# A change to a kernel

A Trainium2 kernel in raw Bass. Each change is traced through the code before it is run; then its result is given, and at the end why.

## The inputs

From the reference program:

~~~python
kernel_name = 'mk_recurrent_d1_jaxref_r8_94d95e'
~~~

The reference program's inputs, by name, type and shape:

~~~text
L0_attn_x: float32 [4, 512, 256]
L0_attn_Wq: float32 [256, 2048]
L0_attn_Wk: float32 [256, 512]
L0_attn_Wv: float32 [256, 512]
L0_attn_Wo: float32 [2048, 256]
L0_ffn_gate_w: float32 [16, 256]
L0_ffn_w_gate_up: float32 [16, 256, 352]
L0_ffn_w_down: float32 [16, 176, 256]
L0_ffn_shared_gate_up: float32 [256, 704]
L0_ffn_shared_down: float32 [352, 256]
~~~

## The kernel

This version passes the check below. Parts that the changes do not touch are left out, as marked.

~~~python
from contextlib import ExitStack
import concourse.bass as bass
from concourse import mybir
F32 = mybir.dt.float32
F16 = mybir.dt.float16
BF16 = mybir.dt.bfloat16
U32 = mybir.dt.uint32
ACT = mybir.ActivationFunctionType
ALU = mybir.AluOpType
AX = mybir.AxisListType
P = 128
B, S, D = 4, 512, 256
KC = D // P
TOK = B * S
NT = TOK // P
# ... lines 16 to 18 left out
NG = B * NKV
E_ROUTED, INTER, TOP_K = 16, 176, 2
# ... lines 21 to 29 left out
R_TILES = (TOP_K * TOK + E_ROUTED * (P - 1)) // P
R_TILES = -(-R_TILES // 4) * 4
TAGS = 4
DX = D + TAGS
# ... lines 34 to 39 left out
FILLS = 4
GROUP = 4
# ... lines 42 to 60 left out
ITEMS_TILE = ["q0", "v", "q1", "o0", "k", "o1", "q2", "o2", "q3", "o3", "tile"]
# ... lines 62 to 64 left out
SCATTER_FROM, LOOP_FROM, LOOP_TO, LATE = 8, 9, 13, NG - 2
ROT = ["q0", "q1", "k", "q2", "q3"]
ROT_BUF = {"q0": 0, "q1": 1, "q2": 0, "k": 2, "q3": 1}
ROT_BUF_PROLOGUE = {**ROT_BUF, "q2": 2}
EARLY_ITEMS = [ITEMS_FIRST, ITEMS_G0, ITEMS_X1, ITEMS_X2, ITEMS_X3, ITEMS_LOOP, ITEMS_RANK, ITEMS_LOOP, ITEMS_TILE]
X_BATCH = {2: 1, 3: 2, 4: 3}
# ... lines 71 to 74 left out
class Round:
    def __init__(self, i, kind="loop"):
        self.i, self.kind = i, kind
        self.first, self.last, self.prologue = kind == "first", kind == "last", kind == "prologue"
        self.early = i if isinstance(i, int) and 0 <= i < LOOP_FROM else None
# ... lines 80 to 93 left out
    def item(self, name):
        return self.base + self.items.index(name) + 1
    def bank(self, name):
        return (self.odd + self.items.index(name)) % 2
# ... lines 98 to 120 left out
        self.after = like - ROUTED_END - FIRST_PAIR if like >= ROUTED_END else -GROUPS
# ... lines 122 to 140 left out
    def ring(self, of, back=0):
# ... lines 142 to 153 left out
def build(nc, x, wq, wk, wv, wo, gate_t, w_gate_up, w_down, shared_gu, shared_down, rope, ident, mask, iota, tri, rows, digits, out):
    with ExitStack() as ctx:
        def sb(name, shape, dt):
            return ctx.enter_context(nc.sbuf_tensor(name, shape, dt))
        def sem(name):
            return ctx.enter_context(nc.semaphore(name))
# ... lines 160 to 164 left out
        ones_b = sb("ones_b", [P, P], BF16)
        iota_f = sb("iota_f", [P, R_TILES], F32)
        digit = sb("digit", [P, R_TILES // GROUP + 1], F32)
# ... lines 168 to 175 stand in the diff
        xn_t = s_sb[:].rearrange("p (t d) -> p t d", d=D)
        xnT = [sb("xnT_hi", [P, KC * TOK], F16), sb("xnT_lo", [P, KC * TOK], BF16)]
        stats = sb("stats", [P, NT, 6], F32)
        mv = sb("mv", [P, NT, 2], F32)
        rstd = sb("rstd", [P, NT], F32)
        var = sb("var", [P, NT], F32)
# ... lines 182 to 187 stand in the diff
        top = sb("top", [P, NT, 8], F32)
        topi = sb("topi", [P, NT, 8], U32)
        topf = sb("topf", [P, NT, 2], F32)
        sel_both = sb("sel", [P, TOP_K, NT, E_ROUTED], F32)
        sel = [sel_both[:, n] for n in range(TOP_K)]
# ... lines 193 to 202 left out
        compare = sb("compare", [P, R_TILES * E_ROUTED], F32)
        count = compare[:, E_ROUTED * E_ROUTED:E_ROUTED * (E_ROUTED + NT)].rearrange("p (e t) -> p e t", t=NT)
        mask_f, tri_f = compare[:, 0:P], compare[:, P:2 * P]
        slot_u = sb("slot_u", [P, NT * TOP_K], U32)
        slot_to = sb("slot_to", [P, NT, TOP_K], F32)
        tiles = sb("tiles", [P, E_ROUTED], F32)
        tiles_to = sb("tiles_to", [P, E_ROUTED], F32)
# ... lines 210 to 215 stand in the diff
        tile_w = compare[:, R_TILES:2 * R_TILES]
        row_u = sb("row_u", [P, R_TILES], U32)
        NSTG, SCOLS = 6, 1024
        stage = sb("stage", [P, NSTG * SCOLS], F32)
        ERING = 5
        shared_s = [sb("shared_hi", [P, SHARED_W], F16), sb("shared_lo", [P, SHARED_W], BF16)]
        ARENA = 102400
        arena = sb("arena", [P, ARENA // 4], F32)
        taken = [0]
# ... lines 225 to 233 left out
        rot_from = taken[0]
        rot_a = [carve(S, F32) for _ in range(3)]
        rot_b = [carve(S, F32) for _ in range(3)]
        early_free = taken[0]
        qT, kT, v_s = split(GH * S), split(S), split(S)
# ... lines 239 to 247 stand in the diff
        xT_from = taken[0]
        xT = [split(KC * P) for _ in range(4)]
        xT_all = [arena[:, xT_from + r * KC * P:xT_from + (r + 1) * KC * P].bitcast(BF16) for r in range(4)]
        ys = carve(4 * D, F32).rearrange("p (r d) -> p r d", r=4)
# ... lines 252 to 261 left out
        waited = sb("waited", [P, 2, len(SCORE_UNITS)], F32)
# ... lines 263 to 267 left out
        ys_dram = nc.dram_tensor("ys_dram", ((TOP_K * NT + R_TILES) * P, D), F32).ap()
        bank = [ctx.enter_context(nc.psum_tensor(f"bank{n}", [P, 512], F32)) for n in range(8)]
        score_bank, pt_bank, o_bank, misc_bank = bank[0:3], bank[3:5], bank[5], bank[6:8]
# ... lines 271 to 274 left out
        const_cast, zeroed, filled, fill_out, mask_zero = sem("const_cast"), sem("zeroed"), sem("filled"), sem("fill_out"), sem("mask_zero")
        w_hi, w_lo = sem("w_hi"), sem("w_lo")
        var_ready, rooted = sem("var_ready"), sem("rooted")
# ... lines 278 to 284 left out
        aggregated, newton, rows_hi, rows_lo, rows_zero, xnT_in = sem("aggregated"), sem("newton"), sem("rows_hi"), sem("rows_lo"), sem("rows_zero"), sem("xnT_in")
        passed_known, meta_read = sem("passed_known"), sem("meta_read")
        slots_ready, tile_known = sem("slots_ready"), sem("tile_known")
# ... lines 288 to 292 left out
        misc_ps, misc_free = sem("misc_ps"), sem("misc_free")
# ... lines 294 to 316 left out
            return stage[:, n % NSTG * SCOLS:(n % NSTG + 1) * SCOLS]
        X_TILES = (slice(0, QT), slice(QT, 2 * QT), slice(2 * QT, NT))
# ... lines 319 to 324 stand in the diff
            return row_t[:, t, 0:D // 2].bitcast(F16), row_t[:, t, D // 2:D].bitcast(BF16)
        def o_cols(rd, j):
# ... lines 327 to 338 left out
        over = compare[:, 0:E_ROUTED * E_ROUTED].rearrange("p (e m) -> p e m", m=E_ROUTED)
# ... lines 340 to 350 left out
        def _(sp):
            x_t, x_at = x.rearrange("b (t p) d -> p (b t) d", p=P), xn_t
            def load_weights(n):
# ... lines 354 to 360 left out
                if n >= NSTG:
                    sp.wait_ge(w_lo, n - NSTG + 1)
                sp.dma_start(w_stage(n).rearrange("p (c n) -> p c n", n=host.shape[2]), host).then_inc(stage_in[n % NSTG], 16)
            def load_x(g):
                sp.dma_start(x_at[:, X_TILES[g]], x_t[:, X_TILES[g]]).then_inc(x_in[g], 16)
            load_x(0)
            sp.dma_start(ident_f[:], ident).then_inc(ident_in, 16)
            load_weights(0)
            load_weights(1)
            sp.dma_start(tab[:], rope.rearrange("a p s -> p a s")).then_inc(tab_in, 16)
# ... lines 371 to 373 left out
            for dst, host in ((mask_f, mask), (tri_f, tri), (iota_f[:], iota), (row_id[:], rows), (digit[:], digits)):
                sp.dma_start(dst, host).then_inc(const_in, 16)
            load_x(2)
            for n in range(W_FIRST, N_CHUNKS - 2):
                load_weights(n)
# ... lines 379 to 385 stand in the diff
            for half in range(E_SHARED):
                for c in range(KC):
                    at = SHARED_AT + half * WG + c * GU
                    sp.dma_start(stage[:, at:at + GU].rearrange("p (w n) -> p w n", w=2),
# ... lines 390 to 394 left out
            sp.dma_start(stage[0:SHARED_ROWS[-1], at + full * D:at + (full + 1) * D], shared_down[full * P:, :]).then_inc(shared_in, 16)
            for e in range(E_ROUTED):
                if e == ERING - E_SHARED:
                    sp.wait_ge(shared_w, 2)
                if e >= ERING:
                    sp.wait_ge(expert_low, e - ERING + 1)
# ... lines 401 to 405 left out
                if e == ERING - 1:
                    sp.wait_ge(scattered, SCATTERED)
                    sp.dma_start(meta[:], xs_tiles[:, :, D:DX]).then_inc(meta_in, 16)
            def load_rows(m, k):
                host = xs_dram[bass.ds(m * P, P), 0:D].bitcast(BF16)
                sp.dma_start_transpose(xT_all[k].rearrange("p (c t) -> p c t", t=P), host).then_inc(xs_in[k], 16)
            sp.wait_ge(misc_free, ATTENTION_ITEMS)
            for m in range(4):
                load_rows(m, m)
            with sp.Fori(1, R_TILES // 4) as r:
                for k in range(4):
                    sp.wait_ge(gu_ps, r * 4 + (SH_FIRST + k - 3))
                    load_rows(r * 4 + k, k)
            sp.wait_ge(expert_low, E_ROUTED)
            sp.dma_start(x_back, x_t).then_inc(x_again, 16)
            sp.wait_ge(down_ps, SH_TILES + R_TILES)
            for n in range(4):
                sp.wait_ge(ys_out[n], 16 * (R_TILES // 4))
            ys_t = ys_dram[0:TOP_K * TOK, :].rearrange("(t p k) d -> p t k d", p=P, k=TOP_K)
            for g in range(GROUPS):
                t = slice(g * BACK, (g + 1) * BACK)
                sp.dma_start(back[:, t], ys_t[:, t]).then_inc(back_in[g], 16)
            out_t = out.rearrange("b (t p) d -> p (b t) d", p=P)
            for g in range(GROUPS):
                sp.wait_ge(summed, g + 1)
                t = slice(g * BACK, (g + 1) * BACK)
                sp.dma_start(out_t[:, t], s_sb[:, t.start * D:t.stop * D].rearrange("p (t d) -> p t d", d=D)).then_inc(stored, 16)
            sp.wait_ge(stored, 16 * GROUPS)
        @block.gpsimd
        def _(pool):
            pool.memset(fill, 0.0).then_inc(zeroed, 1)
            pool.memset(ones_b[:], 1.0).then_inc(zeroed, 1)
            pool.memset(mask_b[:, 0:S - P], 0.0).then_inc(mask_zero, 1)
            def weights_lo(n):
                hi, lo = w_split(n)
# ... lines 441 to 449 stand in the diff
            def rotate_sum(name, item):
                buf = ROT_BUF[name]
                pool.wait_ge(misc_free, item)
                pool.tensor_tensor(rot_a[buf], rot_a[buf], rot_b[buf], ALU.add).then_inc(rot_add, 1)
            def rotate_lo(name, count, bufs=ROT_BUF):
                buf = bufs[name]
# ... lines 456 to 458 left out
                pool.tensor_tensor(dst, rot_a[buf], hi, ALU.subtract).then_inc(rot_lo, 1)
# ... lines 460 to 466 left out
            rotate_lo("q0", PROLOGUE.rot("q0"))
            rotate_sum("q1", PROLOGUE.item("q1"))
            weights_lo(3)
            rotate_lo("q1", PROLOGUE.rot("q1"))
            divide(0, 0)
# ... lines 472 to 478 stand in the diff
                    ins = pool.tensor_tensor(shared_s[1][rows_, to], stage[rows_, at], shared_s[0][rows_, to], ALU.subtract)
                ins.then_inc(shared_w, 1)
# ... lines 481 to 485 left out
            def split_lo(b):
                hi, lo = row_halves(token_tiles(b))
                pool.wait_ge(rows_hi, b + 1)
                pool.tensor_tensor(lo, xn_t[:, token_tiles(b), :], hi, ALU.subtract).then_inc(rows_lo, 1)
            def clear_sum(b):
                pool.wait_ge(rows_lo, b + 1)
# ... lines 492 to 497 stand in the diff
                pool.tensor_tensor(r, inv, inv, ALU.mult).then_inc(newton, 1)
                pool.wait_ge(newton, 1)
                pool.tensor_tensor(r, r, v, ALU.mult).then_inc(newton, 1)
                pool.wait_ge(newton, 2)
                pool.tensor_scalar(r, r, -0.5, 1.5, ALU.mult, ALU.add).then_inc(newton, 1)
                pool.wait_ge(newton, 3)
                pool.tensor_tensor(inv, inv, r, ALU.mult).then_inc(newton, 1)
                pool.wait_ge(newton, 4)
                pool.tensor_tensor(shift[:, LATER], mv[:, LATER, 0], inv, ALU.mult).then_inc(newton, 1)
                pool.wait_ge(newton, 5)
                pool.tensor_scalar(shift[:, LATER], shift[:, LATER], -1.0, None, ALU.mult).then_inc(scaled, 1)
            def scatter(t, n):
                pool.indirect_dma_start(xs_dram, bass.IndirectOffsetOnAxis(slot_u[:, bass.ds(t * TOP_K + n, 1)], 0),
                                        row_sb[:, bass.ds(t * DX, DX)], None).then_inc(scattered, 16)
            def tag_slots():
                pool.wait_ge(slots_ready, 1)
                pool.tensor_scalar(row_t[:, :, D + 3], slot_to[:, :, 1], 1.0, None, ALU.add).then_inc(slot_tagged, 1)
            def passed_tiles():
                pool.wait_ge(tiles_known, 1)
                pool.tensor_scalar(passed[:], tiles_to[:], digit[:, R_TILES // GROUP:R_TILES // GROUP + 1], None, ALU.is_le).then_inc(passed_known, 1)
            def read_tags():
                pool.wait_ge(meta_in, 16)
                pool.tensor_tensor(second, meta[:, :, 3], own_slot, ALU.subtract).then_inc(meta_read, 1)
                pool.wait_ge(meta_read, 1)
                pool.tensor_scalar(second, second, 0.0, None, ALU.is_equal)
                pool.tensor_tensor(tile_w, meta[:, :, 1], meta[:, :, 0], ALU.subtract).then_inc(meta_read, 1)
                pool.wait_ge(meta_read, 2)
                pool.tensor_tensor(tile_w, tile_w, second, ALU.mult).then_inc(meta_read, 1)
                pool.wait_ge(meta_read, 3)
                pool.tensor_tensor(tile_w, tile_w, meta[:, :, 0], ALU.add)
                pool.tensor_tensor(second, second, meta[:, :, 2], ALU.add).then_inc(meta_read, 1)
            def shift_logits():
                pool.wait_ge(topped, QT)
                pool.tensor_tensor(prob[:], logit[:], top[:, :, 0:1].to_broadcast(TE), ALU.subtract).then_inc(rt_shift, 1)
# ... lines 532 to 538 left out
            def select():
                pool.wait_ge(selected, 1)
                pool.tensor_tensor(sel_b[:].rearrange("p (t e) -> p t e", e=E_ROUTED), sel[0], sel[1], ALU.add).then_inc(chosen, 1)
# ... lines 542 to 546 left out
            def rank_sums():
                pool.wait_ge(scanned, 1)
                pool.tensor_tensor(count, total[:], count, ALU.subtract).then_inc(offset_ready, 1)
                pool.wait_ge(offset_ready, 1)
                pool.tensor_tensor(slot[:], slot[:], count.rearrange("p e t -> p t e"), ALU.add).then_inc(offset_ready, 1)
            def tag():
# ... lines 553 to 560 left out
                pool.tensor_tensor(held[:], ends[:, 1:E_ROUTED + 1], ends[:, 0:E_ROUTED], ALU.subtract).then_inc(held_ready, 1)
                pool.wait_ge(held_ready, 1)
                pool.tensor_tensor(over, held[:].rearrange("p (e o) -> p e o", o=1).to_broadcast(EM),
                                   steps128[:].rearrange("p (o m) -> p o m", o=1).to_broadcast(EM), ALU.subtract).then_inc(over_ready, 1)
            def slots():
                pool.wait_ge(tiles_known, 1)
                pool.tensor_tensor(offset[:], tiles_to[:], tiles[:], ALU.subtract).then_inc(offset_ready, 1)
                pool.wait_ge(offset_ready, 3)
                pool.tensor_scalar(offset[:], offset[:], float(P), None, ALU.mult).then_inc(offset_ready, 1)
# ... lines 570 to 654 left out
        def _(act):
            act.dma_start(gate_f[:], gate_t.rearrange("(c p) e -> p c e", p=P)).then_inc(gate_in, 16)
            act.wait_ge(gate_in, 16)
            act.copy(gate_s[0][:], gate_f[:].rearrange("p c e -> p (c e)")).then_inc(const_cast, 1)
            def weights_hi(n):
                act.wait_ge(stage_in[n % NSTG], 16 * (n // NSTG + 1))
                act.copy(w_split(n)[0], w_stage(n)).then_inc(w_hi, 1)
# ... lines 662 to 666 left out
            def split_hi(b):
# ... lines 668 to 671 left out
                act.copy(row_halves(token_tiles(b))[0], xn_t[:, token_tiles(b), :]).then_inc(rows_hi, 1)
            def xnT_hi_part(b, c, ps):
                act.copy(xnT[0][:, c * TOK + b * S:c * TOK + (b + 1) * S], ps).then_inc(xnT_hi, 1)
            def x_item_in(rd, c):
                b = X_BATCH[rd.early]
                name = f"x{b}{c}"
                at = c * TOK + b * S
                ps = misc_bank[rd.bank(name)][:]
# ... lines 680 to 685 stand in the diff
                act.wait_ge(xnT_ps, c + 1)
                xnT_hi_part(0, c, xnT_bank[c][:])
            act.wait_ge(ident_in, 16)
            act.copy(ident_h[:], ident_f[:])
            act.copy(ident_b[:], ident_f[:]).then_inc(const_cast, 1)
            weights_hi(2)
            weights_hi(3)
            def rotate_hi(name, count, bufs=ROT_BUF):
                act.wait_ge(rot_add, count)
                dst = kT[0] if name == "k" else qT[0][:, int(name[1]) * S:(int(name[1]) + 1) * S]
                act.copy(dst, rot_a[bufs[name]]).then_inc(rot_hi, 1)
            def value_hi(rd):
                act.wait_ge(misc_ps, rd.item("v"))
                act.copy(v_s[0], misc_bank[rd.bank("v")][:]).then_inc(v_hi, 1)
            def exponentials(h, par, units=(0, 1, 2)):
                for u in units:
                    unit = SCORE_UNITS[u]
                    act.wait_ge(maxed, h * 3 + u + 1)
                    for qt, col in unit:
                        n = (qt + 1) * P
                        ins = act.activation(probs[par][:, P_AT[qt]:P_AT[qt] + n], score_bank[u][:, col:col + n], ACT.Exp, scale=-1.0,
                                             bias=nmax[:, par, qt:qt + 1], accum_out=rsum[:, par, qt:qt + 1])
                    ins.then_inc(exped, 1)
            def probs_hi(h, j, units):
                for u in units:
# ... lines 711 to 716 stand in the diff
            def output_hi(rd, j):
                act.wait_ge(pv, rd.head(j) + 1)
                act.copy(oT[0][:, o_cols(rd, j)], o_bank[:]).then_inc(o_hi, 1)
            rotate_hi("k", PROLOGUE.rot("k"))
            act.wait_ge(const_in, 16 * 5)
            act.copy(mask_b[:, S - P:S], mask_f).then_inc(const_cast, 1)
            act.copy(tri_b[:], tri_f).then_inc(const_cast, 1)
            act.copy(digit_b[:], digit[:, 0:R_TILES // GROUP]).then_inc(const_cast, 1)
# ... lines 725 to 729 left out
            def expert_hi_part(e):
# ... lines 731 to 733 left out
                if e == AHEAD:
                    act.wait_ge(misc_free, ATTENTION_ITEMS)
# ... lines 736 to 738 left out
            def shared_hi_part(half):
                act.wait_ge(shared_in, 16 * (KC * E_SHARED + 2))
                for rows_, to, at in shared_parts(half):
                    ins = act.copy(shared_s[0][rows_, to], stage[rows_, at])
                ins.then_inc(shared_hi, 1)
            def round_(rd):
                for j in range(GH - 1):
                    h, par = rd.head(j + 1), (j + 1) % 2
# ... lines 747 to 754 stand in the diff
                        if rd.first:
                            probs_hi(rd.head(j), j, (0, 1))
                        exponentials(h, par)
                        if not rd.first:
# ... lines 759 to 782 left out
                    if rd.early in X_BATCH and j > 0:
                        x_item_in(rd, j - 1)
                    if rd.early in (2, 3) and j > 0:
# ... lines 786 to 791 stand in the diff
                        expert_hi_part(1)
                        expert_hi_part(2)
# ... lines 794 to 823 left out
            def step(st):
# ... lines 825 to 833 left out
                if st.y and st.routed(LAG):
# ... lines 835 to 838 left out
                    act.activation(ys[:, st.ring(4, LAG), :], y_bank[st.parity(LAG)][:, 0:D], ACT.Copy,
                                   scale=tile_w[:, bass.ds(m, 1)]).then_inc(ys_ready, 1)
                if st.like == SH_FIRST - 2:
                    act.wait_ge(meta_read, 4)
                    act.copy(row_u[:], second).then_inc(rows_known, 1)
# ... lines 844 to 858 left out
        def _(dve):
            chain = [0]
            def then(ins):
                chain[0] += 1
                ins.then_inc(rt, 1)
                dve.wait_ge(rt, chain[0])
            dve.wait_ge(const_cast, 1)
            dve.tensor_tensor(gate_s[1][:], gate_f[:].rearrange("p c e -> p (c e)"), gate_s[0][:], ALU.subtract).then_inc(gate_lo, 1)
# ... lines 867 to 876 left out
            def first_roots():
                t = token_tiles(0)
                v, r, inv = var[:, t], root[:, t], rstd[:, t]
                dve.wait_ge(aggregated, 2)
# ... lines 881 to 886 stand in the diff
                then(dve.tensor_tensor(inv, inv, r, ALU.mult))
            def later_roots():
                dve.wait_ge(aggregated, 2 * QT)
                dve.tensor_scalar(var[:, LATER], mv[:, LATER, 1], EPS, None, ALU.add).then_inc(var_ready, 1)
            def normalise_first():
                for t in range(QT):
                    dve.tensor_scalar(xn_t[:, t, :], xn_t[:, t, :], mv[:, t, 0:1], rstd[:, t:t + 1],
                                      ALU.subtract, ALU.mult).then_inc(xn_first, 1)
            def xnT_lo_part(b, c, ps):
# ... lines 896 to 901 stand in the diff
            normalise_first()
            for c in range(KC):
                xnT_lo_part(0, c, xnT_bank[c][:]).then_inc(xnT_lo, 1)
            def top_values(b):
                for t in range(NT)[token_tiles(b)]:
# ... lines 907 to 913 left out
            def compare_indices():
                dve.wait_ge(differ, 1)
                dve.tensor_scalar(sel_both[:], pick_both[:], 0.0, None, ALU.is_equal).then_inc(selected, 1)
            def sum_probs():
                dve.wait_ge(rt_exp, 1)
                dve.tensor_reduce(zsum[:], prob[:], AX.X, ALU.add).then_inc(rt_sum, 1)
            def sum_weights():
                dve.wait_ge(weighed, 1)
                for n in range(TOP_K):
                    dve.tensor_reduce(weight[:, n, :], pick[n], AX.X, ALU.add)
                dve.wait_ge(rt_sum, 1)
                dve.reciprocal(zsum[:], zsum[:]).then_inc(rt_sum, 1)
            def ranks_out(rd):
# ... lines 927 to 932 stand in the diff
                dve.wait_ge(copied, 1)
                flat = count.rearrange("p e t -> p (e t)")
                dve.tensor_tensor_scan(total[:].rearrange("p e t -> p (e t)"), flat, flat, 0.0, ALU.add, ALU.max).then_inc(scanned, 1)
            def place(part):
# ... lines 937 to 939 left out
                if part == 1:
                    dve.wait_ge(placed, 1)
                    dve.tensor_reduce(tiles[:], over, AX.X, ALU.add).then_inc(placed, 1)
                if part == 2:
                    dve.wait_ge(placed, 2)
                    dve.tensor_tensor_scan(tiles_to[:], tiles[:], tiles[:], 0.0, ALU.add, ALU.max).then_inc(tiles_known, 1)
                if part == 3:
                    dve.wait_ge(to_sum, 1)
                    for n in range(TOP_K):
                        ins = dve.tensor_reduce(slot_to[:, :, n], pick[n], AX.X, ALU.add)
                    ins.then_inc(slots_ready, 1)
# ... lines 951 to 967 stand in the diff
                dve.tensor_tensor(rot_b[buf][0:half, :], ps[half:DH, :], tab[half:DH, sin, :], ALU.mult)
                dve.tensor_tensor(rot_b[buf][half:DH, :], ps[0:half, :], tab[0:half, sin, :], ALU.mult).then_inc(misc_free, 1)
            def value_lo(rd):
                dve.wait_ge(v_hi, rd.i + 1)
                dve.tensor_tensor(v_s[1], misc_bank[rd.bank("v")][:], v_s[0], ALU.subtract).then_inc(misc_free, 1)
            def row_max(h, par, units=(0, 1, 2)):
                for u in units:
                    unit = SCORE_UNITS[u]
                    dve.wait_ge(scores, h * 3 + u + 1)
                    dve.memset(waited[:, par, u:u + 1], 0.0)
# ... lines 978 to 982 left out
            def invert_sums(h, par):
                dve.wait_ge(exped, h * 3 + 3)
                dve.reciprocal(rinv[:, par, :], rsum[:, par, :]).then_inc(inverted, 1)
            def probs_lo(h, j, units):
                for u in units:
                    at, cols = PT_UNIT_COLS[u]
                    dve.wait_ge(pt_hi, h * 3 + u + 1)
                    dve.tensor_tensor(pT[j % 2][1][:, at:at + cols], pt_bank[(3 * j + u) % 2][:, 0:cols], pT[j % 2][0][:, at:at + cols],
                                      ALU.subtract).then_inc(pt_lo, 1)
            def output_lo(rd, j):
                dve.wait_ge(o_hi, rd.head(j) + 1)
                cols = o_cols(rd, j)
                dve.tensor_tensor(oT[1][:, cols], o_bank[:], oT[0][:, cols], ALU.subtract).then_inc(o_lo, 1)
            def add_projection(rd, q):
                at = ((rd.i - 1) // NKV) * (QT * D) + q * D
                dve.wait_ge(misc_ps, rd.item(f"o{q}"))
                dve.wait_ge(misc_free, rd.item(f"o{q}") - 4)
                dve.tensor_tensor(s_sb[:, bass.ds(at, D)], misc_bank[rd.bank(f"o{q}")][:, 0:D], s_sb[:, bass.ds(at, D)],
                                  ALU.add).then_inc(misc_free, 1)
# ... lines 1002 to 1004 left out
            def first_sum(name):
                buf = ROT_BUF_PROLOGUE[name]
                dve.wait_ge(misc_free, PROLOGUE.item(name))
# ... lines 1008 to 1013 left out
            dve.wait_ge(mask_zero, 1)
# ... lines 1015 to 1017 left out
            def logits(rd, b):
                item = rd.item(f"g{b}")
                dve.wait_ge(misc_ps, item)
                dve.tensor_copy(logit[:, b * QT:(b + 1) * QT, :],
                                misc_bank[rd.bank(f"g{b}")][:, 0:QT * E_ROUTED].rearrange("p (t e) -> p t e", e=E_ROUTED)).then_inc(misc_free, 1)
            def routing(rd, at):
# ... lines 1024 to 1030 left out
                if rd.early in (1, 3, 4) and at in (1, 2):
                    b = LOGITS_AT[rd.early, 0]
                    dve.wait_ge(misc_free, rd.item(f"g{b}"))
                    (top_values, top_indices)[at - 1](b)
                if rd.early == 5 and at == 0:
                    dve.wait_ge(misc_free, rd.base)
# ... lines 1037 to 1050 left out
                    place(3)
            def round_(rd):
                i = rd.i
# ... lines 1054 to 1063 stand in the diff
                    h, par = rd.head(j + 1), (j + 1) % 2
# ... lines 1065 to 1070 stand in the diff
                            first_rope("q3", PROLOGUE.rot("q1"))
                            probs_lo(rd.head(j), j, (0, 1))
                        routing(rd, 0)
                        rope("q0", (h, par))
                        if not rd.first:
                            probs_lo(rd.head(j), j, (0, 1))
                        if not rd.first:
                            output_lo(rd, -1)
# ... lines 1079 to 1085 stand in the diff
                            dve.wait_ge(rows_zero, 4)
                        if not rd.first:
                            add_projection(rd, j - 1)
                    probs_lo(rd.head(j), j, (2,))
                    if (rd.early, j) in LOGITS_AT:
                        logits(rd, LOGITS_AT[rd.early, j])
                    if rd.early == 6 and j == 0:
# ... lines 1093 to 1099 stand in the diff
                routing(rd, 3)
                if not rd.last:
                    row_max(rd.head(GH), 0)
                output_lo(rd, 2)
                rope("q3", None if rd.last else (rd.head(GH), 0))
# ... lines 1105 to 1126 left out
            def add_pair(g):
                t = ffn_rows(g)
                dve.wait_ge(back_in[g], 16)
                dve.tensor_tensor(back[:, t, 0, :], back[:, t, 0, :], back[:, t, 1, :], ALU.add).then_inc(pair_sum, 1)
            def add_shared(g):
# ... lines 1132 to 1135 left out
                dve.tensor_tensor(y, y, back[:, t, 0, :], ALU.add).then_inc(ffn_sum, 1)
# ... lines 1137 to 1173 left out
        def _(pe):
            def transpose_x_item(rd, c):
                b = X_BATCH[rd.early]
                name = f"x{b}{c}"
                ps = misc_bank[rd.bank(name)][:]
                pe.wait_ge(rows_lo, b + 1)
                pe.wait_ge(misc_free, rd.item(name) - 2)
# ... lines 1181 to 1192 left out
            def router(rd, b):
                pe.wait_ge(gate_lo, 1)
                pe.wait_ge(xnT_in, KC * b)
                pe.wait_ge(misc_free, rd.item(f"g{b}") - 2)
                ps = misc_bank[rd.bank(f"g{b}")]
# ... lines 1198 to 1205 left out
            def rank(rd):
                pe.wait_ge(chosen, 1)
                pe.wait_ge(zeroed, 2)
                pe.wait_ge(misc_free, rd.item("rank") - 2)
                ps, n = misc_bank[rd.bank("rank")], NT * E_ROUTED
                pe.matmul(ps[:, 0:n], tri_b[:], sel_b[:], start=True, stop=True)
# ... lines 1212 to 1222 stand in the diff
                b, g = i // NKV, i % NKV
                if not (rd.prologue and item <= 2):
                    pe.wait_ge(misc_free, item - 2)
                tokens = [t[:, bass.ds(b * S, TOK + S)] for t in xnT]
# ... lines 1227 to 1235 left out
            def project_values(rd):
                i, item, ps = rd.i, rd.item("v"), misc_bank[rd.bank("v")]
                b, g = i // NKV, i % NKV
                pe.wait_ge(misc_free, item - 2)
# ... lines 1240 to 1287 left out
            def project_out(rd, q):
                i, item, ps = rd.i - 1, rd.item(f"o{q}"), misc_bank[rd.bank(f"o{q}")]
# ... lines 1290 to 1381 left out
            def step(st):
# ... lines 1383 to 1415 left out
                if st.y:
# ... lines 1417 to 1421 left out
                    elif ROUTED_END <= st.like - LAG < ROUTED_END + 2 * E_SHARED:
                        pe.wait_ge(ys_ready, R_TILES - 1 + st.tile(LAG) - SH_TILES)
# ... lines 1424 to 1437 left out
def kernel(**inputs):
# ... lines 1439 to 1445 left out
    cos = np.cos(np.concatenate([freqs, freqs], -1)).astype(np.float64)
    sin = np.sin(np.concatenate([freqs, freqs], -1)).astype(np.float64)
    scale = (pos.astype(np.float64) + 32.0) / 64.0
    xs = np.stack([np.repeat(scale[:, None], half, 1), np.repeat(1.0 / scale[:, None], half, 1)], -1).reshape(S, DH)
    sgn = np.concatenate([-np.ones(half), np.ones(half)])
    qs, ks = xs / np.sqrt(DH), 1.0 / xs
    tables = [cos * qs, np.roll(sin * sgn * qs, -half, 1), cos * ks, np.roll(sin * sgn * ks, -half, 1)]
# ... lines 1453 to 1459 stand in the diff
    place = tile - GROUP * group + LAG
    digits = np.where((place >= 0) & (place < GROUP + LAG) & (tile < R_TILES), float(E_ROUTED) ** np.clip(place, 0, GROUP + LAG - 1), 0.0)
    arrays = {
        "x": inputs["L0_attn_x"], "wq": inputs["L0_attn_Wq"], "wk": inputs["L0_attn_Wk"], "wv": inputs["L0_attn_Wv"],
        "wo": inputs["L0_attn_Wo"], "gate_t": np.asarray(inputs["L0_ffn_gate_w"]).T, "w_gate_up": inputs["L0_ffn_w_gate_up"],
# ... lines 1465 to 1467 left out
        "iota": np.tile(np.arange(R_TILES, dtype=np.float32), (P, 1)), "tri": np.triu(np.ones((P, P), np.float32), 1),
# ... lines 1469 to 1476 left out
~~~

## The check

Each version is built for the chip and then run in the instruction-level simulator with its race detector on. The run must end, and the outputs must be finite and agree with the reference within bounds. A version can fail by a data race, a semaphore race, a deadlock, NaN or inf, wrong values, a read of memory that it has not written, or a refusal by the build. The simulator fills memory that was never written with NaN and refuses most reads of bytes that still belong to an earlier tile. The race detector takes semaphore waits and drains, with what follows from them, as order. Queue order serves between TensorE's matmuls and transposes, except in the row-tile case below; on another engine it does not order a compute instruction's write after an earlier compute instruction's read, whatever the distance. It also counts as data races, when nothing orders them, two engines on one PSUM bank and 32-partition quadrant, reads included; two matmuls from different row tiles of one tiling mode into one bank and quadrant; and two Pool instructions in which different Q7 cores both read or both write the same 16 partitions, the cores being counted from each operand's start partition. A wait on an engine's compute instruction covers its earlier compute instructions. Most reads of SBUF or PSUM bytes last written under another tensor's name are refused, padding included.

## Change 1, to the kernel above

~~~diff
--- before.py
+++ after.py
@@ -168,8 +168,8 @@
         digit_b = sb("digit_b", [P, R_TILES // GROUP], BF16)
         tab = sb("tab", [P, 4, S], F32)
         s_sb = sb("s_sb", [P, NT * D], F32)
-        row_id = sb("row_id", [P, NT + R_TILES // FILLS + R_TILES], F32)
-        own_slot = row_id[:, NT + R_TILES // FILLS:]
+        row_id = sb("row_id", [P, NT + 1 + R_TILES], F32)
+        own_slot = row_id[:, NT + 1:]
         row_sb = sb("row_sb", [P, NT * DX], F32)
         row_t = row_sb[:].rearrange("p (t d) -> p t d", d=DX)
         y_sb = row_sb[:, 0:NT * D]
@@ -182,6 +182,8 @@
         root = sb("root", [P, NT], F32)
         shift = root
         power = sb("power", [P, NT], F32)
+        x_seen = sb("x_seen", [P, 1], F32)
+        warm = sb("warm", [P, 1], F32)
         gate_f = sb("gate_f", [P, KC, E_ROUTED], F32)
         gate_s = [sb("gate_hi", [P, KC * E_ROUTED], F16), sb("gate_lo", [P, KC * E_ROUTED], BF16)]
         logit = sb("logit", [P, NT, E_ROUTED], F32)
@@ -210,6 +212,8 @@
         offset = sb("offset", [P, E_ROUTED], F32)
         slot = logit
         passed = sb("passed", [P, E_ROUTED], BF16)
+        tile_e = sb("tile_e", [P, 1], F32)
+        tile_b = sb("tile_b", [P, 1], BF16)
         group_u = sb("group_u", [1, R_TILES // GROUP], U32)
         meta = sb("meta", [P, R_TILES, TAGS], F32)
         second = compare[:, 0:R_TILES]
@@ -239,9 +243,7 @@
         wo_s = split(NH * D)
         probs = [carve(PCOLS, F32) for _ in range(2)]
         pT = [split(PCOLS) for _ in range(2)]
-        fill_at = taken[0]
         oT = split(2 * GH * S)
-        fill = arena[:, fill_at:fill_at + R_TILES // FILLS * DX].rearrange("p (t d) -> p t d", d=DX)
         taken[0] = 0
         expert_at = carve(E_ROUTED * WE, F32)
         expert_s = [expert_at.bitcast(F16), expert_at.bitcast(BF16)]
@@ -319,6 +321,8 @@
         LATER = slice(QT, NT)
         FILL_TILES = R_TILES // FILLS
         SCATTERED = 16 * TOP_K * NT
+        fill = compare[:, 2 * P:2 * P + DX]
+        fill_rows = fill.rearrange("p (o d) -> p o d", o=1).to_broadcast([P, FILL_TILES, DX])
         def token_tiles(b):
             return slice(b * QT, (b + 1) * QT)
         def row_halves(t):
@@ -379,7 +383,7 @@
             sp.wait_ge(filled, 1)
             xs_tiles = xs_dram.rearrange("(t p) d -> p t d", p=P)
             for c in range(FILLS):
-                sp.dma_start(xs_tiles[:, c * FILL_TILES:(c + 1) * FILL_TILES], fill).then_inc(fill_out, 16)
+                sp.dma_start(xs_tiles[:, c * FILL_TILES:(c + 1) * FILL_TILES], fill_rows).then_inc(fill_out, 16)
             for n in range(N_CHUNKS - 2, N_CHUNKS):
                 load_weights(n)
             sp.wait_ge(w_lo, N_CHUNKS)
@@ -441,9 +445,6 @@
                 pool.wait_ge(w_hi, n + 1)
                 pool.tensor_tensor(lo, w_stage(n), hi, ALU.subtract).then_inc(w_lo, 1)
             pool.memset(power[:], -0.5).then_inc(mask_zero, 1)
-            pool.wait_ge(mask_zero, 2)
-            pool.wait_ge(var_ready, 1)
-            pool.tensor_tensor(rstd[:, token_tiles(0)], var[:, token_tiles(0)], power[:, token_tiles(0)], ALU.pow).then_inc(rooted, 1)
             pool.wait_ge(xn_first, QT)
             for n in range(W_EARLY):
                 weights_lo(n)
@@ -472,7 +473,7 @@
             rotate_lo("q2", PROLOGUE.rot("q2"), ROT_BUF_PROLOGUE)
             pool.wait_ge(const_in, 16 * 5)
             pool.wait_ge(zeroed, 1)
-            pool.tensor_copy(fill[:, :, D + 2], row_id[:, NT:NT + FILL_TILES]).then_inc(filled, 1)
+            pool.tensor_copy(fill[:, D + 2:D + 3], row_id[:, NT:NT + 1]).then_inc(filled, 1)
             def shared_lo(half):
                 pool.wait_ge(shared_hi, half + 1)
                 for rows_, to, at in shared_parts(half):
@@ -492,6 +493,7 @@
                 pool.memset(s_sb[:, b * QT * D:(b + 1) * QT * D], 0.0).then_inc(rows_zero, 1)
             def refine_roots():
                 v, r, inv = var[:, LATER], root[:, LATER], rstd[:, LATER]
+                pool.wait_ge(mask_zero, 2)
                 pool.wait_ge(var_ready, 2)
                 pool.tensor_tensor(inv, v, power[:, LATER], ALU.pow).then_inc(rooted, 1)
                 pool.wait_ge(rooted, 2)
@@ -680,6 +682,9 @@
                 act.wait_ge(misc_ps, rd.item(name))
                 act.copy(xnT[0][:, at:at + S], ps.bitcast(F16)[:, 0:S])
                 act.copy(xnT[1][:, at:at + S], ps.bitcast(BF16)[:, S:2 * S]).then_inc(xnT_in, 1)
+            act.wait_ge(var_ready, 1)
+            act.activation(root[:, token_tiles(0)], var[:, token_tiles(0)], ACT.Sqrt).then_inc(rooted, 1)
+            act.activation(warm[:], gate_f[:, 0, 0:1], ACT.Exp, scale=0.0)
             weights_hi(0)
             weights_hi(1)
             for c in range(KC):
@@ -711,6 +716,11 @@
                     at, cols = PT_UNIT_COLS[u]
                     act.wait_ge(pt_ps, h * 3 + u + 1)
                     act.copy(pT[j % 2][0][:, at:at + cols], pt_bank[(3 * j + u) % 2][:, 0:cols]).then_inc(pt_hi, 1)
+            def count_passed():
+                act.wait_ge(passed_known, 1)
+                act.activation(passed[:, 0:E_ROUTED - 1], passed[:, 0:E_ROUTED - 1], ACT.Copy, accum_out=tile_e[:]).then_inc(tile_known, 1)
+                act.wait_ge(tile_known, 1)
+                act.copy(tile_b[:], tile_e[:]).then_inc(tile_known, 1)
             def slots_in():
                 act.wait_ge(slots_ready, 1)
                 act.copy(slot_u[:], slot_to[:].rearrange("p t n -> p (t n)")).then_inc(slots_out, 1)
@@ -747,8 +757,6 @@
                     if rd.early == 5 and j == 2:
                         act.wait_ge(rt_shift, 1)
                         act.activation(prob[:], prob[:], ACT.Exp).then_inc(rt_exp, 1)
-                    if rd.first and j == 2:
-                        act.wait_ge(fill_out, 16 * FILLS)
                     if j == 2:
                         output_hi(rd, 0)
                     if j == 0:
@@ -786,6 +794,8 @@
                         normalise(rd.early, j - 1)
                     if rd.early == SCATTER_FROM and j == 0:
                         slots_in()
+                    if rd.early == SCATTER_FROM and j == 2:
+                        count_passed()
                     if rd.late and j == 1:
                         shared_hi_part(1)
                     if rd.last and j == 1:
@@ -881,6 +891,7 @@
                 then(dve.tensor_scalar(v, mv[:, t, 1], EPS, None, ALU.add))
                 dve.sem_inc(var_ready, 1)
                 dve.wait_ge(rooted, 1)
+                then(dve.reciprocal(inv, r))
                 then(dve.tensor_tensor(r, inv, inv, ALU.mult))
                 then(dve.tensor_tensor(r, r, v, ALU.mult))
                 then(dve.tensor_scalar(r, r, -0.5, 1.5, ALU.mult, ALU.add))
@@ -896,6 +907,10 @@
                 at = c * TOK + b * S
                 dve.wait_ge(xnT_hi, b * KC + c + 1)
                 return dve.tensor_tensor(xnT[1][:, at:at + S], ps, xnT[0][:, at:at + S], ALU.subtract)
+            def free_x(rd, c):
+                if rd.early in X_BATCH:
+                    dve.wait_ge(xnT_in, KC * (X_BATCH[rd.early] - 1) + c + 1)
+                    dve.memset(x_seen[:], 0.0).then_inc(misc_free, 1)
             statistics(0)
             aggregates(0)
             first_roots()
@@ -927,6 +942,7 @@
                 rank_bank = misc_bank[rd.bank("rank")]
                 dve.wait_ge(misc_ps, rd.item("rank"))
                 dve.wait_ge(indexed, QT)
+                dve.wait_ge(fill_out, 16 * FILLS)
                 dve.tensor_copy(count, rank_bank[:, NT * E_ROUTED:2 * NT * E_ROUTED].rearrange("p (t e) -> p e t", e=E_ROUTED)).then_inc(copied, 1)
                 dve.tensor_copy(slot[:], rank_bank[:, 0:NT * E_ROUTED].rearrange("p (t e) -> p t e", e=E_ROUTED)).then_inc(misc_free, 1)
             def scan_counts():
@@ -951,17 +967,13 @@
             def tile_groups(rd):
                 dve.wait_ge(misc_ps, rd.item("tile"))
                 dve.tensor_copy(group_u[:], misc_bank[rd.bank("tile")][0:1, 0:R_TILES // GROUP]).then_inc(misc_free, 1)
-            def rotate_products(name, item, bank_n, freed, inverted_head=None, bufs=ROT_BUF, copied_x=None):
+            def rotate_products(name, item, bank_n, freed, inverted_head=None, bufs=ROT_BUF):
                 ps, buf = misc_bank[bank_n], bufs[name]
                 cos, sin = (2, 3) if name == "k" else (0, 1)
                 dve.wait_ge(misc_ps, item)
                 if freed is not None:
                     dve.wait_ge(rot_lo, freed)
-                if copied_x is not None:
-                    dve.wait_ge(xnT_in, copied_x)
-                ins = dve.tensor_tensor(rot_a[buf], ps[:], tab[:, cos, :], ALU.mult)
-                if copied_x is not None:
-                    ins.then_inc(misc_free, 1)
+                dve.tensor_tensor(rot_a[buf], ps[:], tab[:, cos, :], ALU.mult)
                 half = DH // 2
                 if inverted_head is not None:
                     invert_sums(*inverted_head)
@@ -1054,10 +1066,9 @@
                 freed = {"q0": i * 5 + 4, "q1": i * 5 + 5, "k": i * 5 + 3, "q2": i * 5 + 6, "q3": i * 5 + 7}
                 if rd.first:
                     freed["q0"], freed["k"] = PROLOGUE.rot("q0"), PROLOGUE.rot("q2")
-                def rope(name, inverted_head=None, x_half=None):
+                def rope(name, inverted_head=None):
                     if not rd.last:
-                        copied_x = KC * (X_BATCH[rd.early] - 1) + x_half + 1 if rd.early in X_BATCH and x_half is not None else None
-                        rotate_products(name, rd.item(name), rd.bank(name), freed[name], inverted_head, copied_x=copied_x)
+                        rotate_products(name, rd.item(name), rd.bank(name), freed[name], inverted_head)
                     elif inverted_head is not None:
                         invert_sums(*inverted_head)
                 for j in range(GH - 1):
@@ -1065,6 +1076,7 @@
                     if j == 2:
                         routing(rd, 1)
                         output_lo(rd, 0)
+                        free_x(rd, 0)
                     row_max(h, par)
                     if j == 0:
                         if rd.first:
@@ -1079,7 +1091,7 @@
                         value_lo(rd)
                     else:
                         probs_lo(rd.head(j), j, (0, 1))
-                        rope(("q0", "q1", "k")[j], (h, par), 0 if j == 2 else None)
+                        rope(("q0", "q1", "k")[j], (h, par))
                         if rd.early == 1 and j == 1:
                             dve.wait_ge(rows_zero, 1)
                         if rd.early == 5 and j == 1:
@@ -1093,7 +1105,8 @@
                         ranks_out(rd)
                 routing(rd, 2)
                 output_lo(rd, 1)
-                rope("q2", None, 1)
+                free_x(rd, 1)
+                rope("q2")
                 if not rd.first:
                     add_projection(rd, 2)
                 probs_lo(rd.head(3), 3, (0, 1))
@@ -1212,11 +1225,10 @@
                 pe.matmul(ps[:, n:2 * n], ones_b[:], sel_b[:], start=True, stop=True).then_inc(misc_ps, 1)
             def group_tiles(rd):
                 pe.wait_ge(const_cast, 5)
-                pe.wait_ge(passed_known, 1)
+                pe.wait_ge(tile_known, 2)
                 pe.wait_ge(misc_free, rd.item("tile") - 2)
-                for e in range(E_ROUTED - 1):
-                    ins = pe.matmul(misc_bank[rd.bank("tile")][0:1, 0:R_TILES // GROUP], passed[0:R_TILES, e:e + 1], digit_b[0:R_TILES, :],
-                                    start=(e == 0), stop=(e == E_ROUTED - 2))
+                ins = pe.matmul(misc_bank[rd.bank("tile")][0:1, 0:R_TILES // GROUP], tile_b[0:R_TILES, :], digit_b[0:R_TILES, :],
+                                start=True, stop=True)
                 ins.then_inc(misc_ps, 1)
             def project(rd, name):
                 i, item, ps = rd.i + 1, rd.item(name), misc_bank[rd.bank(name)]
@@ -1453,7 +1465,7 @@
     rope = np.ascontiguousarray(np.stack([t.T for t in tables]).astype(np.float32))
     token = np.arange(NT)[None, None] * P + np.arange(P)[:, None, None]
     rows = (TOP_K * token).reshape(P, NT)
-    empty = TOP_K * TOK + np.arange(R_TILES // FILLS)[None] * P + np.arange(P)[:, None]
+    empty = TOP_K * TOK + np.arange(P)[:, None]
     own = np.arange(R_TILES)[None] * P + np.arange(P)[:, None] + 1
     rows = np.concatenate([rows, empty, own], 1).astype(np.float32)
     tile, group = np.arange(P)[:, None], np.arange(R_TILES // GROUP)[None]
~~~

### Trace

1. Hunks in order.
- `row_id` shrinks from 16+12+48 to 16+1+48 columns (R_TILES = 6128//128 = 47, rounded to 48), and `own_slot` starts at 17.
- New `x_seen`, `warm`, `tile_e` (F32) and `tile_b` (BF16), each [P,1].
- `fill` leaves the arena for `compare[:, 256:516]`; `fill_rows` broadcasts it to [P,12,260], and the four fill DMAs read it.
- Pool loses the first-batch `pow`. ACT gains a `Sqrt` into `root` and an `Exp` into `warm`; DVE gains a reciprocal.
- The `mask_zero` wait moves into `refine_roots`.
- The fill tag copy becomes one column.
- ACT gains `count_passed`, using `tile_known`. PE's 15 matmuls become one.
- The `fill_out` wait moves from ACT's first round to DVE's `ranks_out`.
- The x-item release moves from `rotate_products` to `free_x`.
- On the host, `empty` becomes one column, 4096+p.

2. Shapes. The host concatenates [P,16], [P,1] and [P,48], giving 65 columns, equal to `row_id`. `own_slot` is then 48 columns, as `read_tags` needs against `meta[:, :, 3]`. `fill[:, D + 2:D + 3]` is [P,1] against `row_id[:, NT:NT + 1]`. Source and destination of each fill DMA are [P,12,260]. A repeated source is legal by the Trainium skill on DMA (a source may repeat; a destination may not). These agree. SBUF growth is four one-column tensors less 44 bytes, so no sum is formed.

3. Does `fill` in `compare` collide? `compare` has 768 columns. `mask_f` and `tri_f` hold 0:256, `over` 0:256, `second` 0:48, `tile_w` 48:96, `count` 256:512. Only `count` overlaps. Its first printed writer is `dve.tensor_copy(count, ...)`, now after `dve.wait_ge(fill_out, 16 * FILLS)`, i.e. all 64. The writes to `fill` are the memset (`zeroed` 1) and the tag copy after `pool.wait_ge(zeroed, 1)`; SP waits `filled`. Chain: memset, copy, DMA, `fill_out`, count. Closed by that wait. Any unprinted alias of `compare` cannot be judged.

4. The removed ACT wait protected `oT`, which shared the arena with the old `fill`; that sharing is gone. Are the scatters into `xs_dram` still after the fills? `slot_u` depends on ranks, hence on `copied` and on DVE's `fill_out` wait in the rank round. The order survives through `slots_ready`. SP's fills need only prologue work by Pool, so DVE cannot be stuck there on anything of its own round.

5. Roots. DVE computes v, `then` waits, `sem_inc(var_ready)`. ACT waits 1, writes `root[:, 0:QT]`, and `rooted` becomes 1. DVE waits 1, then `reciprocal(inv, r)` is waited on before r is overwritten. Could Pool's increment meet DVE's wait? Pool's `pow` waits `var_ready` 2, given only in `later_roots`, after DVE has passed `rooted` 1. No mixed increment is possible. Pool's own wait for 2 needs both. The Newton step v·inv² refines the Sqrt error. `power` is read after `mask_zero` 2, now waited inside `refine_roots`. `Exp` on `gate_f` with scale 0 reads a column already waited through `gate_in`, and gives 1.

6. `free_x`. For early 2, 3, 4, b = 1, 2, 3: the waits are `xnT_in` 1,2 / 3,4 / 5,6, the same numbers the deleted `copied_x` gave. Release order: at j=2, between the new place and the old one lie `row_max` and `probs_lo`, neither printed with a `misc_free` increment, so x0 still precedes k. For c=1 it sits directly before `rope("q2")`. Deadlock? `output_lo(rd, 0)` just before already waits for `o_hi`, which ACT gives at j=2, after `x_item_in(rd, 0)` at j=1. So the c=0 wait asks nothing new. The c=1 wait was in `rope("q2")` directly after the same place. The memset completes after ACT's bank reads, so the bank is free. Repeated writes to `x_seen` have cross-engine waits between them.

7. `count_passed`. Pool writes `passed` after `tiles_known`; ACT waits `passed_known`, sums columns 0..14 into `tile_e`, waits `tile_known` 1, casts to `tile_b`, and `tile_known` becomes 2. PE waits 2. Counts 0..15 are exact in BF16, and digit powers of 16 are too, so one matmul over 48 partitions equals the former sum over e. Deadlock? ACT waits at round 8, j=2, after `slots_in`, whose `slots_ready` follows place(2) and so `tiles_known`. Where Pool calls `passed_tiles` is left out, as is any other use of `tile_known`. Nothing printed breaks it.

8. The empty rows. Before, tile t in copy c had tag 4096 + (t mod 12)·128 + p; now every tile has 4096 + p. `read_tags` leaves, for an untouched row, `second` = (0 == own_slot) + tag = 0 + 4096 + p, since own_slot is at least 1. `row_u` copies it, so every unfilled row of every tile at partition p is sent to the same `ys_dram` row. Inside one tile the p differ, so no duplicate occurs within a DMA.

9. Across tiles: 48·128 − 4096 = 2048 rows stay empty. Expert tails hold at most 16·127 = 2032 of them, so empties exist in several tiles, and any wholly unused tiles lie consecutively at the end. Are their output DMAs ordered? The printed facts are a four-slot `ys` ring (`st.ring(4, LAG)`) and four `ys_out[n]` semaphores. A ring reuse orders tile m before m+4. Tiles 12 apart, the old sharers, are covered by that. Tiles m and m+1 use different slots and different `ys_out`; nothing printed orders them. The DMA page states that nothing orders DMAs across engines and that one queue does not order writes. So with m = 46 and 47, if both have partition 127 empty, both write row 4223 with no wait between.

10. Is it harmful in values? `ys_t` reads only rows 0:4096, so the result is unchanged either way. As a race it is two unordered DRAM writes. The lines issuing the output scatters (570 to 654) are left out, so a wait there, or a bound that drops empty rows, cannot be excluded.

11. Weighing. The fill move, roots, x release and count close by `fill_out`, `rooted`, `xnT_in` and `tile_known`. What remains open is the collapse of twelve spill rows to one, which removes the separation that the four-deep ring needed. The forecast is a data race on `ys_dram`'s spill rows. A pass stays possible if unprinted waits order the scatters.

Verdict before the run: it fails with a data race (chance of passing: 46 in 100).

### Result

The version failed with a data race.

~~~text
RaceCondition: Single-core race (core 0)
WRITE(ys_dram) without proper synchronization with prior op WRITE(ys_dram) that updates ys_out1 to 16, but this WRITE only waited on ys_out1 >= 0. Both are SDMA packets (numbered per (queue, engine) ring, over the whole run, in the order their producers registered them): prior is packet #33 on SWDGE queue 0 (qPoolDynamic) engine 15; current is packet #36 on SWDGE queue 0 (qPoolDynamic) engine 15: same ring (engine 15), but no packet from #33 up to (not including) #36 carries DMB or WB, and a bit on the later packet itself orders nothing before it. Remedy: DMB or WB on the earlier packet (or on [cut]
Prior Instruction I-1140 :  PL DMACopy out=[dt.float32@ys_dram_set:[[256, 10240], [1, 256]]] in=[dt.float32@arena_set+20736:[[25600, 128], [1, 256]], dt.uint32@row_u_set+1:[[48, 128], [1, 1]], R[Pool_last_index_1138]] queue=qPoolDynamic mode=Copy oob_is_err=True cce_op=AluOpType.bypass single_packet=False ant_dge_precooked=False  update:S[ys_out1]+=16
Current Instruction I-1152 :  PL DMACopy out=[dt.float32@ys_dram_set:[[256, 10240], [1, 256]]] in=[dt.float32@arena_set+20480:[[25600, 128], [1, 256]], dt.uint32@row_u_set+4:[[48, 128], [1, 1]], R[Pool_last_index_1150]] queue=qPoolDynamic mode=Copy oob_is_err=True cce_op=AluOpType.bypass single_packet=False ant_dge_precooked=False  update:S[ys_out0]+=16
~~~

## Trying a fix

Step 9 found it: the prior write (`row_u` column 1, `ys_out1`) and the current one (`row_u` column 4, `ys_out0`) share spill rows. A repair can give each tile its own: `read_tags` can add `own_slot` where tag 3 is zero, keeping `fill` narrow.

~~~diff
--- before.py
+++ after.py
@@ -520,10 +520,13 @@
             def read_tags():
                 pool.wait_ge(meta_in, 16)
+                pool.tensor_scalar(tile_w, meta[:, :, 3], 0.0, None, ALU.is_equal)
                 pool.tensor_tensor(second, meta[:, :, 3], own_slot, ALU.subtract).then_inc(meta_read, 1)
                 pool.wait_ge(meta_read, 1)
                 pool.tensor_scalar(second, second, 0.0, None, ALU.is_equal)
-                pool.tensor_tensor(tile_w, meta[:, :, 1], meta[:, :, 0], ALU.subtract).then_inc(meta_read, 1)
+                pool.tensor_tensor(meta[:, :, 3], tile_w, own_slot, ALU.mult)
+                pool.tensor_tensor(meta[:, :, 1], meta[:, :, 1], meta[:, :, 0], ALU.subtract).then_inc(meta_read, 1)
                 pool.wait_ge(meta_read, 2)
-                pool.tensor_tensor(tile_w, tile_w, second, ALU.mult).then_inc(meta_read, 1)
+                pool.tensor_tensor(meta[:, :, 2], meta[:, :, 2], meta[:, :, 3], ALU.add)
+                pool.tensor_tensor(tile_w, meta[:, :, 1], second, ALU.mult).then_inc(meta_read, 1)
                 pool.wait_ge(meta_read, 3)
                 pool.tensor_tensor(tile_w, tile_w, meta[:, :, 0], ALU.add)
@@ -1466,5 +1469,5 @@
     token = np.arange(NT)[None, None] * P + np.arange(P)[:, None, None]
     rows = (TOP_K * token).reshape(P, NT)
-    empty = TOP_K * TOK + np.arange(P)[:, None]
+    empty = np.full((P, 1), TOP_K * TOK - 1)
     own = np.arange(R_TILES)[None] * P + np.arange(P)[:, None] + 1
     rows = np.concatenate([rows, empty, own], 1).astype(np.float32)
~~~

Token rows carry tag 3 of at least 1 and keep their rows; an empty row gets 4095 + `own_slot`, from 4096 to 10239, unique and inside the 10240 rows. Each new read or overwrite follows an existing `meta_read` wait, and the count still ends at 4. The remaining risks are a left-out reader of `meta`, a tighter left-out bound on the scatter, or a second fault hidden by this one; they look smaller than the fault closed. Chance of passing: 83 in 100.

The patched version passed the check.

The pass bears out the cause; the patched version was not run on a chip. The patch cures the fault: empty rows of different tiles no longer meet, and no wait was added. The narrow `fill` stays; `read_tags` gains three Pool instructions, and tags 1 to 3 of `meta` are overwritten. "Each new read or overwrite follows an existing `meta_read` wait" is false for the first one, which follows `meta_in`. The feared left-out reader or bound did not show.

## Why change 1 failed

The rule that decides the case is in the message, and the Trainium skill's DMA page agrees: a shared ring does not order a later DMA's write after an earlier one's; a wait on the earlier one's completion semaphore does. Before the change the sharers were a multiple of 12 tiles apart, and so of four, which the waits of the `ys` ring cover, as far as can be told with those waits in left-out lines; tiles three apart they do not cover.

On a chip the colliding bytes are spill rows; `ys_t` reads only `ys_dram[0:TOP_K * TOK, :]`, so the output should be unharmed (not run): only the checker objects.

The trace in hindsight. Steps 8 and 9 decided it and hold. Step 9's pair 46 and 47 was only an example; the message points likely to tiles 1 and 4. Step 10 left open a wait or a bound in the unprinted scatter lines; the failing run shows that none ordered this pair. Step 7 rested on left-out lines for the place of `passed_tiles` and other uses of `tile_known`; the patched version passed with those lines as they were.

To carry over. When a change merges dummy or spill destinations of scatters, recount which tiles now share a row and whether completion waits, such as those of a buffer ring, order the writes of those tiles, even if nobody reads the row.
